# A change to a kernel

A Trainium2 kernel in raw Bass. Each change is traced through the code before it is run; then its result is given, and at the end why.

## The inputs

From the reference program:

~~~python
kernel_name = 'mk_flamingo_gated_d2_seqx_r4_aa1a4b'
~~~

The reference program's inputs, by name, type and shape:

~~~text
x: float32 [8, 112, 256]
ctx_1024: float32 [8, 375, 256]
mask_Bx1xSxS2_ik1: int32 [8, 1, 112, 375]
mask_BxSxS2_bk1: bool [8, 112, 375]
g_xattn: float32 [2]
g_ffn: float32 [2]
L0_xattn_Wq: float32 [256, 256]
L0_xattn_bq: float32 [256]
L0_xattn_Wk: float32 [256, 256]
L0_xattn_bk: float32 [256]
L0_xattn_Wv: float32 [256, 256]
L0_xattn_bv: float32 [256]
L0_xattn_Wo: float32 [256, 256]
L0_ffn_Ws1: float32 [256, 1024]
L0_ffn_bs1: float32 [1024]
L0_ffn_Ws2: float32 [512, 256]
L0_ffn_bs2: float32 [256]
L0_ffn_We1: float32 [12, 256, 1536]
L0_ffn_be1: float32 [12, 1536]
L0_ffn_We2: float32 [12, 768, 256]
L0_ffn_be2: float32 [12, 256]
L0_ffn_Wr: float32 [256, 12]
L0_ffn_br: float32 [12]
L1_xattn_Wq: float32 [256, 256]
L1_xattn_Wk: float32 [256, 256]
L1_xattn_Wv: float32 [256, 256]
L1_xattn_Wo: float32 [256, 256]
L1_ffn_Wp: float32 [256, 256]
L1_ffn_bp: float32 [256]
L1_ffn_We: float32 [8, 256, 256]
L1_ffn_be: float32 [8, 256]
L1_ffn_Vg: float32 [8, 256, 64]
~~~

## The kernel

This version passes the check below. Parts that the changes do not touch are left out, as marked.

~~~python
from contextlib import ExitStack
import concourse.bass as bass
from concourse import mybir
F32 = mybir.dt.float32
F32R = mybir.dt.float32r
BF16 = mybir.dt.bfloat16
I32 = mybir.dt.int32
U32 = mybir.dt.uint32
U8 = mybir.dt.uint8
ALU = mybir.AluOpType
ACT = mybir.ActivationFunctionType
AX = mybir.AxisListType
B = 8
S = 112
D = 256
KD = D // 128
KEYS = 375
KT = 3
KW = KEYS // KT
# ... lines 20 to 34 left out
SLOT = 128
# ... lines 36 to 42 left out
EP = E1 // 2
C_ID = 0
C_TRI = C_ID + 128
C_HEADQ = C_TRI + S
# ... lines 47 to 69 left out
def above(eng, sem, value):
    if not isinstance(value, int) or value > 0:
        eng.wait_ge(sem, value)
# ... lines 73 to 90 left out
    shape = list(a.shape)
    shape[axis] = n
# ... lines 93 to 100 left out
        def sem(name):
            handles.append(stack.enter_context(nc.semaphore(name)))
            return handles[-1]
# ... lines 104 to 113 left out
        def sb(name, shape, dt=F32, stack=ctx):
            return stack.enter_context(nc.sbuf_tensor(name, shape, dt))
# ... lines 116 to 132 left out
        m.bank = [ctx.enter_context(nc.psum_tensor(f"bank{i}", [128, 512], F32)) for i in range(8)]
# ... lines 134 to 184 left out
def project_context(pe, m, b, u, banks):
    pe.wait_ge(m.ctx_in[u], 8 * (b - u) + 16)
    for part in range(4):
        above(pe, m.kv_copied, 4 * (b - 1) + part + 1)
        bank = banks[part]
# ... lines 190 to 211 left out
def normalise_rows(dve, m, row_stat, row_mv, row_dev, row_rstd, rows_done, x_loaded=None):
# ... lines 213 to 222 left out
    for t in range(B):
        dve.tensor_scalar(m.xn[:, t, :], m.x[:, t, :], m.mv[:, t, 0:1], m.rstd[:, t:t + 1],
                          ALU.subtract, ALU.mult).then_inc(rows_done, 1)
# ... lines 226 to 228 left out
def transpose_rows(pe, m, banks, rows_done, turned, turned_copied):
    for t in range(B):
        pe.wait_ge(rows_done, t + 1)
        above(pe, turned_copied, t - 1)
# ... lines 233 to 240 left out
def silu_attention_phase(nc, d, m):
    sem = m.open_phase(nc)
    with ExitStack() as ctx:
        def sb(name, shape, dt=F32):
            return ctx.enter_context(nc.sbuf_tensor(name, shape, dt))
# ... lines 246 to 274 left out
        o_copied, proj_done, x_done = sem("o_copied"), sem("proj_done"), sem("x_done")
        with nc.Block() as block:
# ... lines 277 to 302 left out
            def _(pool):
# ... lines 304 to 309 left out
                def spread_low(b, u):
                    for g in range(NQ):
                        above(pool, score_done, C * (b - 1))
                        q = q2[:, 1, g, b * S:(b + 1) * S] if isinstance(b, int) else q2[:, 1, g, bass.ds(b * S, S)]
                        pool.tensor_tensor(qd[:, u, 1, g, :, :], spread_over(q, 1, HQ),
                                           spread_over(m.const[:, C_HEADQ:C_HEADQ + HQ], 2, S), ALU.mult).then_inc(qdl_done, 1)
# ... lines 316 to 333 left out
            def _(act):
# ... lines 335 to 346 left out
                def high_keys(b, u):
                    for k in range(KD):
                        act.wait_ge(k_done, KD * b + k + 1)
                        for a in range(2):
                            rows = slice(64 * a, 64 * a + 64)
                            ins = act.activation(ks[rows, u, 2 * k + a, :], m.bank[3 + k][rows, 0:KEYS], ACT.Identity, bias=bk[rows, k:k + 1])
                        ins.then_inc(kh_done, 1)
                def spread_high(b, u):
                    above(act, score_done, C * (b - 1))
                    q = q2[:, 0, :, b * S:(b + 1) * S] if isinstance(b, int) else q2[:, 0, :, bass.ds(b * S, S)]
                    for j in range(HQ):
                        ins = act.activation(qd[:, u, 0, :, j, :], q, ACT.Copy, scale=m.const[:, C_HEADQ + j:C_HEADQ + j + 1])
                    ins.then_inc(qdh_done, 1)
# ... lines 360 to 371 left out
                def silu_batch(b, u):
                    for c in range(C):
                        act.wait_ge(score_done, C * b + c + 1)
                        above(act, pv_done, G * b + c // KT - 1)
# ... lines 376 to 382 left out
            def _(dve):
# ... lines 384 to 389 left out
                def copy_values(b, u):
                    for t in range(KT):
                        dve.wait_ge(v_done, 2 * b + t // 2 + 1)
                        ins = dve.tensor_tensor(v[:, u, t, :], m.bank[3 + t // 2][:KW, (t % 2) * D:(t % 2 + 1) * D], bv[:], ALU.add)
                        if t > 0:
                            ins.then_inc(v_copied, 1)
                def mask_chunks(b, u, g):
                    for t in range(KT):
                        slot = attn[:, (g * KT + t) % AR, :, :]
                        dve.wait_ge(silu_done, C * b + g * KT + t + 1)
                        dve.tensor_tensor(slot, slot, spread_over(keep[:, u, t, :], 1, 4), ALU.mult).then_inc(attn_done, 1)
                def low_keys(b, u):
                    for k in range(KD):
                        dve.wait_ge(kh_done, KD * b + k + 1)
                        for a in range(2):
                            rows = slice(64 * a, 64 * a + 64)
                            ins = dve.scalar_tensor_tensor(out=kl[rows, u, k, :], in0=m.bank[3 + k][rows, 0:KEYS], scalar=bk[rows, k:k + 1],
                                                           in1=ks[rows, u, 2 * k + a, :].bitcast(F32), op0=ALU.add, op1=ALU.subtract)
                        ins.then_inc(kl_done, 1)
                dve.wait_ge(bv_in, 16)
                low_keys(0, 0)
                for n in range(2 * NQ):
# ... lines 412 to 415 left out
                    dve.scalar_tensor_tensor(out=q2[:, 1, n % NQ, half], in0=m.bank[n % 3][:, 0:4 * S], scalar=bq[:, n % NQ:n % NQ + 1],
                                             in1=q2[:, 0, n % NQ, half].bitcast(F32), op0=ALU.add, op1=ALU.subtract).then_inc(ql_copied, 1)
                turn_mask(0, 0)
                dve.wait_ge(gates_done, 1)
                def residual(b):
                    dve.wait_ge(proj_done, b + 1)
                    xb = at(m.x, b).rearrange("p a n -> p (a n)")
                    dve.scalar_tensor_tensor(out=xb, in0=m.bank[7][:S, 0:D], scalar=m.gates[:S, 0:1], in1=xb,
                                             op0=ALU.mult, op1=ALU.add).then_inc(x_done, 1)
# ... lines 425 to 443 left out
            def _(pe):
                def project_keys(b, u):
                    pe.wait_ge(ctx_in[u], 8 * (b - u) + 16)
                    for half in range(KD):
                        above(pe, v_copied, 2 * (b - 1) + half + 1)
# ... lines 449 to 467 left out
                for n in range(2 * NQ):
# ... lines 469 to 471 left out
                    above(pe, ql_copied, n - 2)
# ... lines 473 to 480 left out
                def scores(b, u, g):
# ... lines 482 to 485 left out
                    for t in range(KT):
                        c = g * KT + t
                        above(pe, silu_done, C * b + c - 2)
# ... lines 489 to 492 left out
                def values(b, u, g):
                    if g == 0:
                        pe.wait_ge(v_copied, 2 * (b + 1))
                        above(pe, o_copied, b - 1)
# ... lines 497 to 503 left out
                def project_out(b, u):
                    pe.wait_ge(o_copied, b + 1)
                    above(pe, x_done, b)
                    for g in range(G):
                        mm = pe.matmul(m.bank[7][:S, 0:D], oT[:, u, g, :], wo[:, g, :], start=g == 0, stop=g == G - 1)
                    mm.then_inc(proj_done, 1)
# ... lines 510 to 530 left out
def route_phase(nc, d, m):
    sem = m.open_phase(nc)
    wr, br, ws1, bs1, ws2, bs2, ys, wts, pos, xg_d = m.wr, m.br, m.ws1, m.bs1, m.ws2, m.bs2, m.ys, m.wts, m.pos, m.xg_d
    with ExitStack() as ctx:
        def sb(name, shape, dt=F32):
            return ctx.enter_context(nc.sbuf_tensor(name, shape, dt))
# ... lines 537 to 560 left out
        with nc.Block() as block:
# ... lines 562 to 584 left out
            def _(act):
# ... lines 586 to 591 left out
                for n in range(2 * SM):
                    act.wait_ge(h_done, n + 1)
                    above(act, act_done, n - 1)
# ... lines 595 to 598 left out
            def _(dve):
                count = [0]
                def then(ins):
                    ins.then_inc(step, 1)
# ... lines 603 to 609 left out
                then(dve.tensor_tensor(logit[:], m.bank[7][:S, 0:B * E0].rearrange("p (t e) -> p t e", t=B),
                                       spread_over(br[:], 1, B), ALU.add))
                then(dve.tensor_scalar(logit[:], logit[:], 1.0 / TAU, None, ALU.mult))
                for t in range(B):
                    ins = dve.max(top[:, t, :], logit[:, t, :])
                then(ins)
                dve.tensor_tensor(gap[:], top[:, :, 1], top[:, :, 0], ALU.subtract).then_inc(gap_done, 1)
                for t in range(B):
                    ins = dve.max_index(topi[:, t, :], top[:, t, :], logit[:, t, :])
                then(ins)
# ... lines 620 to 623 left out
                dve.tensor_tensor(both[:], hot[:, 0, :, :], hot[:, 1, :, :], ALU.add).then_inc(both_done, 1)
                dve.wait_ge(ex_done, 1)
                then(dve.tensor_scalar(den[:], ex[:], 1.0, None, ALU.add))
                then(dve.reciprocal(wts[:, 0, :], den[:]))
                then(dve.tensor_tensor(wts[:, 1, :], ex[:], wts[:, 0, :], ALU.mult))
                dve.wait_ge(count_done, 1)
                for t in range(B):
                    then(dve.tensor_tensor(run[:, t + 1, :], m.bank[6][:, t * E0:(t + 1) * E0], run[:, t, :], ALU.add))
                then(dve.tensor_tensor(over[:], spread_over(run[:, B, :], 2, THR),
                                       spread_over(m.const[:, C_THR:C_THR + THR], 1, E0), ALU.is_gt))
                then(dve.tensor_reduce(tiles[:], over[:], AX.X, ALU.add))
                then(dve.tensor_scalar(tiles[:], tiles[:], 1.0, None, ALU.max))
                then(dve.tensor_tensor(low[:], spread_over(tiles[:], 1, E0),
                                       m.const[:, C_LOW:C_LOW + E0 * E0].rearrange("p (a b) -> p a b", a=E0), ALU.mult))
                then(dve.tensor_reduce(start[:], low[:], AX.X, ALU.add))
                then(dve.tensor_tensor(end[:], start[:], tiles[:], ALU.add))
                then(dve.tensor_tensor(base[:], m.bank[7][:S, 128:128 + B * E0].rearrange("p (t e) -> p t e", t=B),
                                       run[:S, 0:B, :], ALU.add))
                then(dve.scalar_tensor_tensor(out=base[:], in0=spread_over(start[:S, :], 1, B), scalar=float(SLOT), in1=base[:],
                                              op0=ALU.mult, op1=ALU.add))
                then(dve.tensor_tensor(picked[:], hot[:], spread_over(base[:], 1, 2), ALU.mult))
                then(dve.tensor_reduce(posf[:], picked[:], AX.X, ALU.add))
# ... lines 646 to 648 left out
                then(dve.tensor_scalar(m.first_tile[:, E0 + 1:E0 + 2], end[0:1, E0 - 1:E0], -1.0, float(ET + 1), ALU.mult, ALU.add))
                then(dve.scalar_tensor_tensor(out=three[:], in0=start[0:1, 1::2], scalar=float(1 << TB), in1=start[0:1, 0::2], op0=ALU.mult, op1=ALU.add))
                then(dve.scalar_tensor_tensor(out=three[:], in0=end[0:1, 1::2], scalar=float(1 << 2 * TB), in1=three[:], op0=ALU.mult, op1=ALU.add))
                then(dve.tensor_copy(m.first_tiles[:], three[:]))
                for n in range(2 * SM):
                    dve.wait_ge(gelu_done, n + 1)
                    dve.scalar_tensor_tensor(out=act_s[:, n % SM, (n // SM) * 4 * S:(n // SM + 1) * 4 * S],
                                             in0=m.bank[2 + 2 * (n % 2)][:, 0:4 * S], scalar=bs1[:, n % SM:n % SM + 1],
                                             in1=gel[:, n % 2, :], op0=ALU.add, op1=ALU.mult).then_inc(act_done, 1)
                for t in range(B):
                    dve.wait_ge(y_done, t + 1)
                    dve.tensor_tensor(ys[:, t, :], m.bank[t % 2][:S, 0:D], bs2[:], ALU.add).then_inc(y_copied, 1)
            @block.tensor
            def _(pe):
# ... lines 663 to 671 left out
                def hidden(n):
                    above(pe, act_done, n - 1)
# ... lines 674 to 688 left out
                for t in range(B):
                    above(pe, y_copied, t - 1)
# ... lines 691 to 700 left out
def turn_slots(pe, m, j):
    pe.wait_ge(m.rows_in, 16 * j + 16)
    above(pe, m.turned_copied, j)
# ... lines 704 to 710 left out
def expert_phase(nc, d, m):
    sem = m.open_phase(nc)
    with ExitStack() as ctx:
        def sb(name, shape, dt=F32):
            return ctx.enter_context(nc.sbuf_tensor(name, shape, dt))
# ... lines 716 to 723 left out
        def experts(eng, expert, tile, after=None):
# ... lines 725 to 736 left out
        with nc.Block() as block:
# ... lines 738 to 757 left out
            def _(act):
                def gelus(j, u):
                    for c in range(C):
                        act.wait_ge(h_done, C * j + c + 1)
                        act.wait_ge(act_done, C * j + c + 1)
                        for i in range(2):
                            ins = act.activation(gel[:, c, i, :], m.bank[c][:, (2 + i) * SLOT:(3 + i) * SLOT], ACT.Gelu,
                                                 bias=m.b1[:, u, HM + 2 * c + i:HM + 2 * c + i + 1])
                        ins.then_inc(gelu_done, 1)
# ... lines 767 to 772 left out
            def _(dve):
                dve.sem_inc(act_done, C)
                dve.sem_inc(y_copied, 1)
                def multiply(j, u):
                    for c in range(C):
                        dve.wait_ge(gelu_done, C * j + c + 1)
                        dve.wait_ge(y_done, j + 1)
                        for i in range(2):
                            ins = dve.scalar_tensor_tensor(out=act_e[:, 2 * c + i, :], in0=m.bank[c][:, i * SLOT:(i + 1) * SLOT],
                                                           scalar=m.b1[:, u, 2 * c + i:2 * c + i + 1], in1=gel[:, c, i, :],
                                                           op0=ALU.add, op1=ALU.mult)
                        ins.then_inc(act_done, 1)
                    dve.wait_ge(y_done, j + 2)
                    dve.wait_ge(y_out, 16 * j + 16)
                    dve.tensor_tensor(y[:], m.bank[4][:, 0:D], m.b2[:, u, :], ALU.add).then_inc(y_copied, 1)
# ... lines 788 to 816 left out
def soft_attention_phase(nc, d, m):
    sem = m.open_phase(nc)
    with ExitStack() as ctx:
        def sb(name, shape, dt=F32):
            return ctx.enter_context(nc.sbuf_tensor(name, shape, dt))
# ... lines 822 to 852 left out
        o_copied, proj_done, x_done = sem("o_copied1"), sem("proj_done1"), sem("x_done1")
# ... lines 854 to 863 left out
        first = [flat[1][:, q * 4 * S:(q + 1) * 4 * S] for q in range(EP)]
# ... lines 865 to 882 left out
        with nc.Block() as block:
            @block.sync
            def _(sp):
# ... lines 886 to 904 left out
                sp.wait_ge(vd_zero, EP)
# ... lines 906 to 910 left out
            def _(pool):
# ... lines 912 to 923 left out
                def spread_low(b, u):
                    for g in range(NQ):
                        above(pool, score_done, H * (b - 1))
                        q = q2[:, 1, g, b * S:(b + 1) * S] if isinstance(b, int) else q2[:, 1, g, bass.ds(b * S, S)]
                        pool.tensor_tensor(qd[:, u, 1, g, :, :], spread_over(q, 1, HQ),
                                           spread_over(m.const[:, C_HEADQ:C_HEADQ + HQ], 2, S), ALU.mult).then_inc(qdl_done, 1)
# ... lines 930 to 939 left out
                for q in range(EP):
                    pool.memset(m.vd[q], 0.0).then_inc(vd_zero, 1)
            @block.scalar
            def _(act):
# ... lines 944 to 968 left out
                def copy_probs(n, slot, bank):
                    act.wait_ge(pT_done, n + 1)
                    above(act, pv_done, n - PR + 1)
                    act.activation(pT[:, slot, :, :], m.bank[bank][:KW, 0:KT * S].rearrange("p (t n) -> p t n", t=KT),
                                   ACT.Copy).then_inc(pTa_copied, 1)
                def batch(b, u):
                    for h in range(H):
                        n = H * b + h
                        act.wait_ge(max_done, n + 1)
                        above(act, pT_done, n - PR + 1)
                        act.activation(p[:, h % PR, :], sm[:, h % PR, :], ACT.Exp, bias=least[:, h % PR:h % PR + 1],
                                       scale=-1.0, accum_out=rsum[:, u, h:h + 1]).then_inc(exp_done, 1)
# ... lines 981 to 999 left out
                for half in range(2):
# ... lines 1001 to 1004 left out
                    for q in range(EP):
                        n = half * EP + q
# ... lines 1007 to 1011 left out
            def _(dve):
                for t in range(B):
                    dve.wait_ge(got[t], 32)
                    dve.scalar_tensor_tensor(out=m.ys[:, t, :], in0=yg[:, 0, t, :], scalar=m.wts[:, 0, t:t + 1], in1=m.ys[:, t, :],
                                             op0=ALU.mult, op1=ALU.add).then_inc(added, 1)
                    dve.wait_ge(added, 2 * t + 1)
                    dve.scalar_tensor_tensor(out=m.ys[:, t, :], in0=yg[:, 1, t, :], scalar=m.wts[:, 1, t:t + 1], in1=m.ys[:, t, :],
                                             op0=ALU.mult, op1=ALU.add).then_inc(added, 1)
                    dve.wait_ge(added, 2 * t + 2)
                    dve.scalar_tensor_tensor(out=m.x[:, t, :], in0=m.ys[:, t, :], scalar=m.gates[:S, 2:3], in1=m.x[:, t, :],
                                             op0=ALU.mult, op1=ALU.add).then_inc(ready, 16 // B)
# ... lines 1023 to 1031 left out
                def turn_mask(b, u):
                    dve.wait_ge(mask_in[u], 8 * (b - u) + 16)
                    dve.tensor_scalar(bias[:, u, :], maskr[:, u, :], 0.0, NEG1, ALU.is_gt, ALU.mult).then_inc(bias_done, 1)
                def maximum(b, u, h):
                    n = H * b + h
                    above(dve, exp_done, n - PR + 1)
                    hold(dve, score_done, n + 1, m.passed)
                    dve.tensor_tensor_reduce(sm[:, h % PR, :], m.bank[(H * u + h) % 3][:S, 0:KEYS], bias[:, u, :], -SCALE, FAR,
                                             ALU.add, ALU.min, least[:, h % PR:h % PR + 1]).then_inc(max_done, 1)
                def copy_probs(n, slot, bank):
                    dve.wait_ge(pT_done, n + 1)
                    above(dve, pv_done, n - PR + 1)
# ... lines 1044 to 1050 left out
                def divide(b, u):
                    dve.wait_ge(rb_done, b + 1)
                    dve.wait_ge(o_copied, b + 1)
                    dve.tensor_tensor(oT[:, u, :, :], m.bank[7][:, 0:G * S].rearrange("p (g n) -> p g n", g=G), oT[:, u, :, :],
                                      ALU.mult).then_inc(norm_done, 1)
                def residual(b, u):
                    dve.wait_ge(proj_done, b + 1)
                    xb = at(m.x, b).rearrange("p a n -> p (a n)")
                    dve.scalar_tensor_tensor(out=xb, in0=m.bank[7][:S, 0:D], scalar=m.gates[:S, 1:2], in1=xb,
                                             op0=ALU.mult, op1=ALU.add).then_inc(x_done, 1)
# ... lines 1061 to 1092 left out
                def half_rows(half):
# ... lines 1094 to 1097 left out
                    for t in range(HB * half, HB * (half + 1)):
                        dve.tensor_scalar(m.xn[:, t, :], m.x[:, t, :], m.mv[:, t, 0:1], m.rstd[:, t:t + 1],
                                          ALU.subtract, ALU.mult).then_inc(rows2, 1)
# ... lines 1101 to 1107 left out
            def _(pe):
# ... lines 1109 to 1114 left out
                def project_queries(half):
                    for g in range(NQ):
                        n = half * NQ + g
                        above(pe, ql_copied, n - 2)
# ... lines 1119 to 1129 left out
                def scores(b, u, h):
# ... lines 1131 to 1134 left out
                    above(pe, max_done, H * b + h - (1 if u == 0 and h < 2 else 2))
# ... lines 1136 to 1143 left out
                        mm = pe.transpose(m.bank[4 + h % 2][:KW, t * S:(t + 1) * S], p[:, h % PR, t * KW:(t + 1) * KW], m.ident[:S, :S])
                    mm.then_inc(pT_done, 1)
                def values(b, u, h):
                    if h == 0:
                        pe.wait_ge(v_in[u], 8 * (b - u) + 16)
                        above(pe, o_copied, b - 1)
                    wait_probs_copied(pe, b, h)
                    g, j = h // 4, h % 4
                    for t in range(KT):
                        mm = pe.matmul(ovbank[u][32 * j:32 * j + DH, g * S:(g + 1) * S], v[:, u, t, h * DH:(h + 1) * DH],
                                       pT[:, h % PR, t, :], start=t == 0, stop=t == KT - 1, tile_position=(0, 32 * j))
                    mm.then_inc(pv_done, 1)
                def turn_sums(b, u):
                    pe.wait_ge(rinv_done, b + 1)
                    above(pe, x_done, b)
                    pe.transpose(m.bank[7][:H, 0:S], rinv[:, u, :], m.ident[:S, :S]).then_inc(rT_done, 1)
                def spread_sums(b, u):
                    pe.wait_ge(rT_copied, b + 1)
                    for g in range(G):
                        mm = pe.matmul(m.bank[7][:, g * S:(g + 1) * S], m.const[:H, C_SPREAD + g * 128:C_SPREAD + (g + 1) * 128],
                                       rT[:, u, :], start=True, stop=True)
                    mm.then_inc(rb_done, 1)
                def project_out(b, u, half):
                    if half == 0:
                        pe.wait_ge(norm_done, b + 1)
                    for g in range(half * G // 2, (half + 1) * G // 2):
                        mm = pe.matmul(m.bank[7][:S, 0:D], oT[:, u, g, :], m.wo1[:, g, :], start=g == 0, stop=g == G - 1)
                    if half == 1:
                        mm.then_inc(proj_done, 1)
                def batch(b, u):
                    first = known(b, 0)
                    for h in range(H):
                        scores(b, u, h)
                        if h >= TL or not first:
                            turn_probs(b if h >= TL else b - 1, (h - TL) % H)
                        if h >= VL:
                            values(b, u, h - VL)
                        elif not first:
                            values(b - 1, 1 - u, H + h - VL)
                        if not first:
                            if h == 3:
                                turn_sums(b - 1, 1 - u)
                            if h == 5:
                                spread_sums(b - 1, 1 - u)
                            for i in range(2):
                                if h == PROJECT[i]:
                                    project_out(b - 1, 1 - u, i)
                pairs(pe, batch)
                for h in range(VL):
                    if h < TL:
                        turn_probs(B - 1, H - TL + h)
                    values(B - 1, 1, H - VL + h)
                turn_sums(B - 1, 1)
                spread_sums(B - 1, 1)
                for half in range(2):
                    project_out(B - 1, 1, half)
                for half in range(2):
                    for t in range(HB * half, HB * (half + 1)):
                        pe.wait_ge(rows2, t + 1)
                        above(pe, turned2_copied, t - 1)
                        for k in range(KD):
                            mm = pe.transpose(m.bank[t % 2][:, k * S:(k + 1) * S], m.xn[:, t, k * 128:(k + 1) * 128], m.ident[:S, :S])
                        mm.then_inc(turned2, 1)
                    pe.wait_ge(turned2_copied, HB * (half + 1))
                    if half == 0:
                        pe.wait_ge(vg_in, 16)
                    for q in range(EP):
                        n = half * EP + q
                        above(pe, xe_copied, n - 1)
                        for k in range(KD):
                            mm = pe.matmul(m.bank[2 + n % 2][:, 0:4 * S], m.vg[:, k, q * 128:(q + 1) * 128],
                                           m.xT[:, k, half * 4 * S:(half + 1) * 4 * S], start=k == 0, stop=k == KD - 1)
                        mm.then_inc(xe_done, 1)
    m.close_phase()
def gated_phase(nc, d, m):
    sem = m.open_phase(nc)
    with ExitStack() as ctx:
        def sb(name, shape, dt=F32):
            return ctx.enter_context(nc.sbuf_tensor(name, shape, dt))
        we, wp = sb("we", [128, KD, E1 * D]), sb("wp", [128, KD, D])
# ... lines 1224 to 1231 stand in the diff
        top, topi, topf = sb("top1", [S, B, 8]), sb("topi1", [S, B, 8], U32), sb("topf1", [S, B, 2])
        hot = sb("hot1", [S, 2, B, E1])
        over, overb, onesb = sb("over1", [S, B, E1]), sb("overb", [S, B, E1], BF16), sb("ones1", [S, S], BF16)
        cnt, some, none = sb("cnt", [S, 1]), sb("some", [S, 1]), sb("none", [S, 1])
        mask, fw, sw, swz = sb("chosen1", [S, B, E1]), sb("fw", [S, B, E1]), sb("sw", [S, B]), sb("swz", [S, B])
        w9, w9T = sb("w9", [S, B, E1 + 1]), sb("w9T", [E1 + 1, B, S])
# ... lines 1238 to 1250 stand in the diff
            @block.sync
            def _(sp):
                sp.dma_start(we[:], d["WeT"].rearrange("(k p) n -> p k n", p=128)).then_inc(we_in, 16)
                sp.dma_start(wp[:], d["WpT"].rearrange("(k p) n -> p k n", p=128)).then_inc(wp_in, 16)
                sp.dma_start(bb[0:E1, :], d["L1_ffn_be"]).then_inc(wp_in, 16)
                sp.dma_start(bb[E1:E1 + 1, :], d["L1_ffn_bp"].partition_broadcast(1)).then_inc(wp_in, 16)
                for t in range(B):
                    sp.wait_ge(tile_done, t + 1)
                    sp.dma_start(d["out"][t], m.x[:, t, :]).then_inc(out_done[t % 2], 16)
                for u in range(2):
                    sp.wait_ge(out_done[u], 16 * B // 2)
            @block.gpsimd
            def _(pool):
                for k in range(KD):
                    pool.tensor_copy(xTh[:, k, :], m.xT[:, k, :]).then_inc(high_done, 1)
                pool.wait_ge(we_in, 16)
                for n in range(2 * EP):
# ... lines 1268 to 1280 stand in the diff
                act.wait_ge(wT_done, 1)
                act.activation(w9T[:, 0:4, :], m.bank[0][:E1 + 1, 0:4 * S].rearrange("p (t n) -> p t n", t=4), ACT.Copy).then_inc(wT_copied, 1)
                act.activation(w9T[:, 4:8, :], m.bank[1][:E1 + 1, 0:4 * S].rearrange("p (t n) -> p t n", t=4), ACT.Copy).then_inc(wT_copied, 1)
                for t in range(B):
                    act.wait_ge(base_done, t + 1)
                    above(act, tile_done, t - 1)
                    act.activation(acc[:, t % 2, :], m.bank[3 - t % 2][:S, 0:D], ACT.Copy).then_inc(base_copied, 1)
            @block.vector
            def _(dve):
                count = [0]
                def then(ins):
                    ins.then_inc(step, 1)
                    count[0] += 1
                    dve.wait_ge(step, count[0])
                dve.memset(onesb[:], 1.0).then_inc(over_done, 1)
                dve.memset(w9[:], 1.0).then_inc(over_done, 1)
                LOW = (7, 10) + tuple(range(14, 14 + 4 * EP, 2))
                def low(i):
                    dve.wait_ge(high_done, i + 1)
                    n = i - KD
# ... lines 1301 to 1311 stand in the diff
                then(dve.tensor_reduce(rmin[:], res[:], AX.X, ALU.min))
                dve.tensor_tensor(gap[:], res[:], spread_over(rmin[:], 2, E1), ALU.subtract).then_inc(gap_done, 1)
                dve.wait_ge(ex_done, 1)
                then(dve.tensor_reduce(rsum[:], ex[:], AX.X, ALU.add))
                then(dve.reciprocal(rinv[:], rsum[:]))
                then(dve.tensor_tensor(rw[:], ex[:], spread_over(rinv[:], 2, E1), ALU.mult))
                then(dve.tensor_scalar(over[:], rw[:], 1.0 / E1, None, ALU.is_gt))
                dve.tensor_copy(overb[:], over[:]).then_inc(over_done, 1)
                for t in range(B):
                    ins = dve.max(top[:, t, :], rw[:, t, :])
                then(ins)
                for t in range(B):
                    ins = dve.max_index(topi[:, t, :], top[:, t, :], rw[:, t, :])
                then(ins)
                then(dve.tensor_copy(topf[:], topi[:, :, 0:2]))
                for c in range(2):
                    then(dve.tensor_tensor(hot[:, c, :, :], spread_over(m.const[:S, C_IOTA:C_IOTA + E1], 1, B),
                                           spread_over(topf[:, :, c], 2, E1), ALU.is_equal))
                dve.wait_ge(cnt_done, 1)
                then(dve.tensor_reduce(cnt[:], m.bank[2][:S, 0:B * E1], AX.X, ALU.max))
                then(dve.tensor_scalar(some[:], cnt[:], 0.0, None, ALU.is_gt))
                then(dve.tensor_scalar(none[:], cnt[:], 0.0, None, ALU.is_equal))
                then(dve.tensor_scalar(mask[:], over[:], some[:, 0:1], None, ALU.mult))
                then(dve.scalar_tensor_tensor(out=mask[:], in0=hot[:, 0, :, :], scalar=none[:, 0:1], in1=mask[:],
                                              op0=ALU.mult, op1=ALU.add))
                then(dve.tensor_tensor(fw[:], rw[:], mask[:], ALU.mult))
                then(dve.tensor_tensor(mask[:], hot[:, 0, :, :], hot[:, 1, :, :], ALU.add))
                then(dve.tensor_tensor(fw[:], fw[:], mask[:], ALU.mult))
                then(dve.tensor_reduce(sw[:], fw[:], AX.X, ALU.add))
                then(dve.tensor_scalar(swz[:], sw[:], 0.0, None, ALU.is_equal))
                then(dve.tensor_tensor(sw[:], sw[:], swz[:], ALU.add))
                then(dve.reciprocal(rinv[:], sw[:]))
                dve.tensor_tensor(w9[:, :, 0:E1], fw[:], spread_over(rinv[:], 2, E1), ALU.mult).then_inc(w_done, 1)
                dve.wait_ge(w_done, 1)
                n = 0
                for t in range(B):
                    dve.wait_ge(base_copied, t + 1)
                    for q in range(EP):
                        dve.wait_ge(e_done, EP * t + q + 1)
                        for a in range(2):
                            e = 2 * q + a
                            ins = dve.scalar_tensor_tensor(out=acc[:, t % 2, :], in0=m.bank[4 + q][:S, a * D:(a + 1) * D],
                                                           scalar=w9[:, t, e:e + 1], in1=acc[:, t % 2, :], op0=ALU.mult, op1=ALU.add)
                            ins.then_inc(e_added, 1)
                            n += 1
                            dve.wait_ge(e_added, n)
                    dve.scalar_tensor_tensor(out=m.x[:, t, :], in0=acc[:, t % 2, :], scalar=m.gates[:S, 3:4], in1=m.x[:, t, :],
                                             op0=ALU.mult, op1=ALU.add).then_inc(tile_done, 1)
            @block.tensor
            def _(pe):
                for n in range(B * EP):
                    above(pe, diff_done, n - 3)
                    pe.matmul(m.bank[4 + n % 4][:S, :], m.xe[n // EP // 4][n % EP][:, (n // EP % 4) * S:(n // EP % 4 + 1) * S], m.vd[n % EP],
                              start=True, stop=True).then_inc(proj_done, 1)
                def experts(t, pairs_of_experts=range(EP)):
                    for q in pairs_of_experts:
                        above(pe, e_added, 2 * (EP * (t - 1) + q + 1))
                        n = 0
                        for xs, ws in ((xTh, weh), (xTh, wel), (xTl, weh)):
                            for k in range(KD):
                                mm = pe.matmul(m.bank[4 + q][:S, :], xs[:, k, t * S:(t + 1) * S], ws[:, k, q * 2 * D:(q + 1) * 2 * D],
                                               start=n == 0, stop=n == 3 * KD - 1)
                                n += 1
                        mm.then_inc(e_done, 1)
                pe.wait_ge(low_done, 2 * EP + KD)
                pe.wait_ge(diff_done, B * EP)
                experts(0, range(0, EP // 2 + 1))
                pe.wait_ge(over_done, 3)
                pe.matmul(m.bank[2][:S, 0:B * E1], onesb[:], overb[:].rearrange("p t e -> p (t e)"), start=True, stop=True).then_inc(cnt_done, 1)
                experts(0, range(EP // 2 + 1, EP))
                def pretrained(t):
                    for k in range(KD):
                        pe.matmul(m.bank[3 - t % 2][:S, 0:D], m.xT[:, k, t * S:(t + 1) * S], wp[:, k, :], start=k == 0, stop=False)
                pe.wait_ge(wp_in, 48)
                pretrained(0)
                pe.wait_ge(w_done, 1)
                for t in range(B):
                    mm = pe.transpose(m.bank[t // 4][:E1 + 1, (t % 4) * S:(t % 4 + 1) * S], w9[:, t, :], m.ident[:S, :S])
                mm.then_inc(wT_done, 1)
                pretrained(1)
                pe.wait_ge(wT_copied, 2)
                for t in range(B):
                    above(pe, base_copied, t - 1)
# ... lines 1395 to 1439 left out
~~~

## The check

Each version is built for the chip and then run in the instruction-level simulator with its race detector on. The run must end, and the outputs must be finite and agree with the reference within bounds. A version can fail by a data race, a semaphore race, a deadlock, NaN or inf, wrong values, a read of memory that it has not written, or a refusal by the build. The simulator fills memory that was never written with NaN and refuses most reads of bytes that still belong to an earlier tile.

## Change 1, to the kernel above

~~~diff
--- before.py
+++ after.py
@@ -1224,8 +1224,10 @@
         weh, wel = sb("weh", [128, KD, E1 * D], F32R), sb("wel", [128, KD, E1 * D], F32R)
         xTh, xTl = sb("xTh", [128, KD, B * S], F32R), sb("xTl", [128, KD, B * S], F32R)
         bb = sb("bb", [E1 + 1, D])
-        diff = sb("diff", [S, 2, 2, D])
-        junk = sb("junk", [S, 2, D])
+        DR = 4
+        diff = sb("diff", [S, DR, 2, D])
+        JR = 4
+        junk, junk_v = sb("junk", [S, JR, D]), sb("junk_v", [S, 2, D])
         r2, res = sb("r2", [S, B, E1]), sb("res", [S, B, E1])
         rmin, rsum, rinv = sb("rmin", [S, B]), sb("rsum", [S, B]), sb("rinv", [S, B])
         gap, ex, rw = sb("gap1", [S, B, E1]), sb("ex1", [S, B, E1]), sb("rw", [S, B, E1])
@@ -1238,13 +1240,17 @@
         acc = sb("acc", [S, 2, D])
         wp_in, we_in = sem("wp_in"), sem("we_in")
         high_done, low_done = sem("high_done"), sem("low_done")
-        proj_done, diff_done, sq_done = sem("gproj_done"), sem("diff_done"), sem("sq_done")
+        proj_done, diff_done, sq_done, sqv_done = sem("gproj_done"), sem("diff_done"), sem("sq_done"), sem("sqv_done")
         gap_done, ex_done, over_done, cnt_done, w_done, wT_done, wT_copied = (sem(n) for n in
             ("ggap_done", "gex_done", "over_done", "cnt_done", "w_done", "wT_done", "wT_copied"))
         base_done, base_copied, e_done, e_added, tile_done = (sem(n) for n in
             ("base_done", "base_copied", "e_done", "e_added", "tile_done"))
         step, res_done = sem("gate_step"), sem("res_done")
         out_done = [sem("out_done0"), sem("out_done1")]
+        def on_act(n):
+            return (0,) if n % 2 == 0 else (0, 1)
+        def squares_to(n):
+            return sum(len(on_act(i)) for i in range(n + 1))
         def part(n):
             return slice((n % EP) * (E1 * D // EP), (n % EP + 1) * (E1 * D // EP))
         with nc.Block() as block:
@@ -1268,13 +1274,16 @@
                     pool.tensor_copy(weh[:, n // EP, part(n)], we[:, n // EP, part(n)]).then_inc(high_done, 1)
             @block.scalar
             def _(act):
+                c = 0
                 for n in range(B * EP):
                     act.wait_ge(diff_done, n + 1)
-                    for a in range(2):
-                        ins = act.activation(junk[:, a, :], diff[:, n % 2, a, :], ACT.Square,
-                                             accum_out=r2[:, n // EP, 2 * (n % EP) + a:2 * (n % EP) + a + 1])
-                        ins.then_inc(sq_done, 1)
-                        act.wait_ge(sq_done, 2 * n + a + 1)
+                    for a in on_act(n):
+                        above(act, sq_done, c - JR + 1)
+                        act.activation(junk[:, c % JR, :], diff[:, n % DR, a, :], ACT.Square,
+                                       accum_out=r2[:, n // EP, 2 * (n % EP) + a:2 * (n % EP) + a + 1]).then_inc(sq_done, 1)
+                        c += 1
+                act.wait_ge(sq_done, c)
+                act.wait_ge(sqv_done, B * EP // 2)
                 act.activation(res[:], r2[:], ACT.Sqrt).then_inc(res_done, 1)
                 act.wait_ge(gap_done, 1)
                 act.activation(ex[:], gap[:], ACT.Exp, scale=-1.0).then_inc(ex_done, 1)
@@ -1301,11 +1310,20 @@
                     w, h, l = ((m.xT[:, i, :], xTh[:, i, :], xTl[:, i, :]) if i < KD else
                                (we[:, n // EP, part(n)], weh[:, n // EP, part(n)], wel[:, n // EP, part(n)]))
                     dve.tensor_tensor(l, w, h.bitcast(F32), ALU.subtract).then_inc(low_done, 1)
+                def square(n):
+                    above(dve, sqv_done, n // 2 - 1)
+                    dve.tensor_tensor_reduce(junk_v[:, n // 2 % 2, :], diff[:, n % DR, 1, :], diff[:, n % DR, 1, :], 1.0, 0.0, ALU.mult, ALU.add,
+                                             r2[:, n // EP, 2 * (n % EP) + 1:2 * (n % EP) + 2]).then_inc(sqv_done, 1)
                 for n in range(B * EP):
                     dve.wait_ge(proj_done, n + 1)
-                    above(dve, sq_done, 2 * (n - 1))
-                    dve.tensor_tensor(diff[:, n % 2, :, :], m.bank[4 + n % 4][:S, :].rearrange("p (a n) -> p a n", a=2),
+                    if n >= DR:
+                        dve.wait_ge(sq_done, squares_to(n - DR))
+                        dve.wait_ge(sqv_done, (n - DR) // 2 + 1)
+                    dve.tensor_tensor(diff[:, n % DR, :, :], m.bank[4 + n % 4][:S, :].rearrange("p (a n) -> p a n", a=2),
                                       spread_over(m.xn[:, n // EP, :], 1, 2), ALU.subtract).then_inc(diff_done, 1)
+                    if n % 2 == 1:
+                        dve.wait_ge(diff_done, n)
+                        square(n - 1)
                     if n in LOW:
                         low(LOW.index(n))
                 dve.wait_ge(res_done, 1)
~~~

### Trace

1. Hunks in order.
 - Buffers: `diff` grows from 2 to `DR = 4` slots, `junk` from 2 to `JR = 4`, and `junk_v` [S, 2, D] is new.
 - Semaphores and helpers: `sqv_done` is added, with `on_act(n)` and `squares_to(n)`.
 - ScalarE: the Square loop uses a running count `c`, waits `c - JR + 1` on `sq_done`, drops the wait after each square, and gains two waits before `Sqrt`.
 - VectorE: `square(n)` handles half 1 of even `n` with `tensor_tensor_reduce`. The reuse wait on `diff` becomes two waits for `n >= DR`. At odd `n` there is a `diff_done` wait and `square(n - 1)`.

2. Constants. The late phase uses `m.bank[4 + q]` for q in `range(EP)`, and `w9T` has E1+1 rows. Banks end at 7, so EP is at most 4. The wait `low_done, 2 * EP + KD` is served by `LOW`, which has 2 + 2*EP entries with KD = 2. Taking EP = 4 and E1 = 8, the loop has B*EP = 32 trips and `LOW` ends at 28, inside it.

3. Coverage of `r2`. Is every column written before `Sqrt`? Column 2*(n%4)+a of row n//4 belongs to (n, a). Even n: ScalarE writes a=0 and `square(n)` writes column 2*(n%4)+1. Odd n: `on_act` gives (0, 1), so ScalarE writes both. VectorE calls `square` at n = 1, 3, ..., 31 for 0, 2, ..., 30, which is 16 calls. ScalarE makes 16 + 32 = 48. Together they make 64 distinct columns. None is written twice, so the two engines never write the same bytes.

4. `Sqrt` input. `act.wait_ge(sq_done, c)` has c = 48 and `act.wait_ge(sqv_done, B * EP // 2)` asks 16. These are exactly the totals, so every accumulator has landed before the read.

5. `junk` reuse on ScalarE. `above(act, sq_done, c - JR + 1)`: c=0..3 gives no positive value. c=4 waits 1, so square 0 (slot 0) is complete. c=20 waits 17, so squares 0..16 are complete, and slot 0 was last used by 16. c=47 waits 44, covering square 43 in slot 3. The removed wait after every square leaves only different junk slots and different accumulator columns in flight. ScalarE is strict FIFO by the Trainium skill's PSUM page, and one engine alone increments `sq_done`, so each count names a definite prefix.

6. Does ScalarE read `diff` too early? `act.wait_ge(diff_done, n + 1)` precedes each n. `diff_done` rises only with VectorE's subtract, so slot n%4 is written before n is read.

7. Does VectorE's own read of `diff` see landed data? The Trainium skill's VectorE page states that DRAIN does not make a same-engine read-after-write safe. At n=1 the code issues subtract 1, then `dve.wait_ge(diff_done, 1)`, so subtract 0 has completed before `square(0)` reads slot 0. At n=17 it waits 17, covering subtract 16. At n=31 it waits 31, covering subtract 30 in slot 2. Subtract 31, possibly in flight, writes slot 3.

8. Overwriting `diff` while ScalarE reads. At n=4, `squares_to(0)` = 1: the one ScalarE square of n=0. At n=5, `squares_to(1)` = 3, counting n=1's two squares. At n=6, 4. At n=17, `squares_to(13)` = 7*1 + 7*2 = 21, all squares through n=13, whose slot 1 is reused. At n=31, `squares_to(27)` = 14*3 = 42. Each value reaches the last reader of the slot.

9. Overwriting `diff` while VectorE's reduce reads. At n=4, `(0)//2 + 1` = 1: `square(0)`, issued at n=1. At n=5, 1 again, and slot 1 has no VectorE reader. At n=6, 2: `square(2)`, issued at n=3. At n=30, 14: `square(26)`, whose index is 13, issued at n=27. No wait asks for a count that VectorE issues later.

10. `junk_v`. `above(dve, sqv_done, n // 2 - 1)`: n=0 and 2 ask nothing and use slots 0 and 1. n=4 asks 1, so slot 0's earlier write is complete. n=30 uses slot 1 and asks 14, covering index 13. The stream is gated by counts already issued.

11. Cycle search. VectorE at n=4 needs ScalarE's first square, which needs `diff_done` 1, already issued. At n=31 it needs 42 squares through n=27, available from diffs 0..27. ScalarE waits `sqv_done` only after its loop; the last increment comes from `square(30)`, needing `sqv_done` 14 and `diff_done` 31. PE needs `diff_done` n-3: at n=4 it asks 1, while VectorE's step 4 waits on PE's 4, not the reverse. `low` waits on `high_done`, produced by GpSimd with no new dependence. No cycle appears.

12. PSUM. Only the subtract reads banks 4..7. PE's rewrite of bank 4+n%4 waits for subtract n-4, and the other banks in flight differ. The new reduce and all ScalarE squares stay in SBUF, so no new bank meeting arises. The later `experts` start after `diff_done` 32.

13. Operands of the new reduce. The phase before uses the argument order out, in0, in1, scale, start value, op0, op1, accumulator: `-SCALE, FAR, ALU.add, ALU.min, least[...]`. Here `1.0, 0.0, ALU.mult, ALU.add, r2[...]` gives the sum of d*d from 0. Both inputs are `diff[:, n % DR, 1, :]`, shape [112, 256], from partition 0, so the differing-quadrant hang rule cannot apply. The output `junk_v` is [112, 256] and the accumulator [112, 1]. All are fp32.

14. Values. Half the columns with odd index now come from fp32 products on VectorE instead of the Square table, whose budget is 1 ULP by the Trainium skill. The change is rounding size. It could flip a threshold or top-2 choice only at a near tie. The printed lines give no sign of one.

15. Space and counts. `diff` adds 4096 bytes, `junk` 2048 and `junk_v` 2048: 8192 per partition. The printed phase buffers come to about 83 KiB with the large ones (`we`, `weh`, `wel` at 16 KiB each, `xTh` and `xTl` 7 KiB each). The persistent `m` buffers are allocated in lines left out, so the total cannot be formed. One further semaphore is added, and `close_phase` is not printed.

16. Weighing. No fault follows from the printed lines. The riskiest new access is the VectorE read of `diff` in `square(n - 1)`, with its later overwrite. `dve.wait_ge(diff_done, n)` closes the first and `dve.wait_ge(sqv_done, (n - DR) // 2 + 1)` the second. Remaining doubt lies in unseen space and in near-tie rounding. The forecast is that the version passes.

Verdict before the run: it passes the check (chance of passing: 88 in 100).

### Result

The version passed the check. It also gave the right result on a Trainium2 chip.

## Why change 1 passed

A near version failed with a data race:

~~~text
RaceCondition: Single-core race (core 0)
WRITE(diff) without proper synchronization with prior op READ(diff) which is DVE instruction #935, but this WRITE is only synchronized with DVE instructions through #933.
Prior Instruction I-7429 : DVE TENSOR_TENSOR_REDUCE wait:S[diff_done]>=1 out=[dt.float32@junk_v_set:[[512, 112], [1, 256]], dt.float32@r2_set+1:[[64, 112], [1, 1]]] in=[dt.float32@diff_set+256:[[1024, 112], [1, 256]], dt.float32@diff_set+256:[[1024, 112], [1, 256]], 0, 1] isa_opcode=174 verify=True op_name=TENSOR_TENSOR_REDUCE rd1_en=True subdim=0 shape=CustomDveShape.TTSS imm2=0.0 row=2 perf_max=0 stateful=False 
[cut]
~~~

From that version to this one:

~~~diff
--- before.py
+++ after.py
@@ -1225,5 +1225,6 @@
         xTh, xTl = sb("xTh", [128, KD, B * S], F32R), sb("xTl", [128, KD, B * S], F32R)
         bb = sb("bb", [E1 + 1, D])
-        diff = sb("diff", [S, 2, 2, D])
+        DR = 4
+        diff = sb("diff", [S, DR, 2, D])
         JR = 4
         junk, junk_v = sb("junk", [S, JR, D]), sb("junk_v", [S, 2, D])
@@ -1279,5 +1280,5 @@
                     for a in on_act(n):
                         above(act, sq_done, c - JR + 1)
-                        act.activation(junk[:, c % JR, :], diff[:, n % 2, a, :], ACT.Square,
+                        act.activation(junk[:, c % JR, :], diff[:, n % DR, a, :], ACT.Square,
                                        accum_out=r2[:, n // EP, 2 * (n % EP) + a:2 * (n % EP) + a + 1]).then_inc(sq_done, 1)
                         c += 1
@@ -1312,11 +1313,12 @@
                 def square(n):
                     above(dve, sqv_done, n // 2 - 1)
-                    dve.tensor_tensor_reduce(junk_v[:, n // 2 % 2, :], diff[:, n % 2, 1, :], diff[:, n % 2, 1, :], 1.0, 0.0, ALU.mult, ALU.add,
+                    dve.tensor_tensor_reduce(junk_v[:, n // 2 % 2, :], diff[:, n % DR, 1, :], diff[:, n % DR, 1, :], 1.0, 0.0, ALU.mult, ALU.add,
                                              r2[:, n // EP, 2 * (n % EP) + 1:2 * (n % EP) + 2]).then_inc(sqv_done, 1)
                 for n in range(B * EP):
                     dve.wait_ge(proj_done, n + 1)
-                    if n > 1:
-                        dve.wait_ge(sq_done, squares_to(n - 2))
-                    dve.tensor_tensor(diff[:, n % 2, :, :], m.bank[4 + n % 4][:S, :].rearrange("p (a n) -> p a n", a=2),
+                    if n >= DR:
+                        dve.wait_ge(sq_done, squares_to(n - DR))
+                        dve.wait_ge(sqv_done, (n - DR) // 2 + 1)
+                    dve.tensor_tensor(diff[:, n % DR, :, :], m.bank[4 + n % 4][:S, :].rearrange("p (a n) -> p a n", a=2),
                                       spread_over(m.xn[:, n // EP, :], 1, 2), ALU.subtract).then_inc(diff_done, 1)
                     if n % 2 == 1:
~~~

The easiest place to break is the overwrite of a `diff` slot whose half 1 was last read by VectorE's own `tensor_tensor_reduce`. ScalarE's count `sq_done` does not cover that read. Here `dve.wait_ge(sqv_done, (n - DR) // 2 + 1)` does: n=4 asks 1, which is `square(0)`, and n=6 asks 2, which is `square(2)`. At n=30 it asks 14, covering `square(26)`, already issued at n=27.

The near version waited only on `sq_done, squares_to(n - 2)`. Its message names the read as DVE #935, with `wait:S[diff_done]>=1` and input `diff_set+256`, which is `square(0)` on half 1 of slot 0. The writer is not named; it is likely the n=2 subtract, the next one into slot 0. That subtract is "only synchronized with DVE instructions through #933". At n=2, `squares_to(0)` is 1, one ScalarE square, and that square itself waited only for `diff_done` 1.

The deciding rule comes from the message: on VectorE a write needs a wait or an explicit drain that covers the earlier read, even on the same engine. The Trainium skill's VectorE page warns of same-engine read-after-write, not of this write-after-read. Four slots with `n % DR` move the reuse back to n-4. Two slots with the new wait is not run.

The trace in hindsight. Step 9 decided it, together with step 8, and step 16 named the same wait.

Two statements are false. Step 12: "Only the subtract reads banks 4..7". The later `scalar_tensor_tensor` with `in0=m.bank[4 + q]` reads them too; the claim holds only inside the loop. Step 15: "about 83 KiB". The printed buffers, with E1 = 8, sum to 90476 bytes, about 88.4 KiB, `w9T` alone being 3584.

Step 5 leaned on FIFO queueing to read `sq_done` counts as a completed prefix; the race detector accepted it. Step 2 inferred EP = 4 and E1 = 8 without the definition of E1. The result settles the open doubts on space and on near-tie rounding for the tested inputs.

To carry over. When part of a buffer's reading moves to another engine with its own semaphore, check that the slot's next write waits for the last reader under each semaphore, also when that reader is on the writer's own engine.
